# A change to a kernel

A Trainium2 kernel in raw Bass. Each change is traced through the code before it is run; then its result is given, and at the end why.

## The inputs

From the reference program:

~~~python
kernel_name = 'mk_gnn_resnorm_d4_gnn_r16_9bc49c'
~~~

The reference program's inputs, by name, type and shape:

~~~text
x: float32 [3125, 128]
src: int32 [50000]
dst: int32 [50000]
edge_attr_128: float32 [50000, 128]
edge_weight: float32 [50000]
L0_gnn_W1: float32 [128, 128]
L0_gnn_b1: float32 [128]
L0_gnn_W2: float32 [128, 128]
L0_gnn_b2: float32 [128]
L0_gnn_W3: float32 [128, 128]
L0_gnn_b3: float32 [128]
L1_gnn_weight_l: float32 [128, 128]
L1_gnn_weight_r: float32 [128, 128]
L1_gnn_att: float32 [1, 4, 32]
L1_gnn_bias: float32 [128]
L2_gnn_W_f: float32 [384, 128]
L2_gnn_b_f: float32 [128]
L2_gnn_W_s: float32 [384, 128]
L2_gnn_b_s: float32 [128]
L3_gnn_conv_W: float32 [10, 128, 128]
L3_gnn_conv_b: float32 [10, 128]
L3_gnn_ln_g: float32 [10, 128]
L3_gnn_ln_b: float32 [10, 128]
L3_gnn_res_W: float32 [128, 128]
L3_gnn_res_b: float32 [128]
L3_gnn_res_g: float32 [128]
L3_gnn_res_beta: float32 [128]
~~~

## The kernel

This version passes the check below. Parts that the changes do not touch are left out, as marked.

~~~python
import numpy as np
import concourse.bass as bass
from concourse import mybir
F32 = mybir.dt.float32
I32 = mybir.dt.int32
BF16 = mybir.dt.bfloat16
F32R = mybir.dt.float32r
ALU = mybir.AluOpType
ACT = mybir.ActivationFunctionType
AX = mybir.AxisListType
N = 3125
E = 50000
D = 128
T = 125
# ... lines 15 to 48 left out
def dram_scratch(nc):
    return {
        "edges": nc.dram_tensor("edge_list", [E + 128, 4], F32).ap(),
        "adj": nc.dram_tensor("adjacency", [NSP, 128, NS, BW], F32).ap(),
        "dinv": nc.dram_tensor("dinv_row", [N], F32).ap(),
        "h_r": nc.dram_tensor("gat_source_rows", [N, D], F32).ap(),
        "pair_dst": nc.dram_tensor("pair_dst_rows", [KP, 128], BF16).ap(),
        "breaks": nc.dram_tensor("segment_break_rows", [4, KP, 128], BF16).ap(),
        "p_src": nc.dram_tensor("gate_source_rows", [N, 2 * D], F32).ap(),
# ... lines 58 to 92 left out
def edge_lanes(nc, c, d, x_src, x_dst, x_w, x, columns):
    from contextlib import ExitStack
    with ExitStack() as ctx:
# ... lines 96 to 111 left out
        place = sb("own_place", [128, GC])
# ... lines 113 to 134 left out
        earlier = c["dinv_b"][:, 2560:2688]
# ... lines 136 to 150 left out
        (s_ld, s_ls, s_lw, s_pad, s_el, s_st, s_ask, s_thr, s_self, s_mask, s_wp, s_v, s_bl, s_cn, s_sr, s_sz, s_ex, s_sm, s_of, s_sh, s_bg,
# ... lines 152 to 166 left out
        def _(act):
# ... lines 168 to 171 left out
            for q in range(NXQ):
                n = min(4, NS - 4 * q)
                act.wait_ge(s_xt, q + 1)
                nc.scalar.copy(c["x_t"][:, :].rearrange("f (p c) -> f c p", c=NS)[:, 4 * q:4 * q + n, :], p_t[:, q % GC, 0:n, 0:T]).then_inc(s_xc, 1)
            for k in range(GC):
                act.wait_ge(s_lt, k + 1)
                nc.scalar.copy(c["lane_words"][:, :, k * 128:(k + 1) * 128], p_t[:, k, 0:3, :]).then_inc(s_tab, 1)
        @block.gpsimd
        def _(pool):
# ... lines 181 to 190 left out
            g.tensor_copy(place[:, :], own_i[:, :]).then_inc(s_self, 1)
# ... lines 192 to 219 left out
        def _(pe):
# ... lines 221 to 235 left out
            pe.wait_ge(s_ex, 1)
# ... lines 237 to 252 left out
        def _(dve):
# ... lines 254 to 262 left out
            o.link(vec.tensor_scalar(wraps[:, :], place[:, :], float(TURN), -float(NSP * GB), ALU.is_ge, ALU.mult))
            o.link(vec.scalar_tensor_tensor(group[:, :], place[:, :], float(HELD * GB), wraps[:, :], ALU.add, ALU.add))
            o.link(vec.tensor_scalar(own[:, 0, :], group[:, :], float(G), None, ALU.mult))
            vec.tensor_scalar(own[:, 1, :], group[:, :], float(NS * G), None, ALU.mult)
            o.link(vec.tensor_tensor(node[:, 0, :, :], node[:, 1, :, :], own[:, 0, :].unsqueeze(2).to_broadcast([128, GC, G]), ALU.add))
# ... lines 268 to 292 left out
            vec.tensor_scalar(ind[:, :, :], ind[:, :, :], -1.0, None, ALU.is_equal).then_inc(s_bg, 1)
# ... lines 294 to 300 left out
            vec.tensor_tensor(extra[:, :], more[:, :], final[:, :], ALU.add).then_inc(s_ex, 1)
# ... lines 302 to 314 left out
def build_adjacency(nc, c, d, stage, ly):
    from contextlib import ExitStack
    with ExitStack() as ctx:
# ... lines 318 to 344 left out
        (s_p, s_oh, s_mm, s_ev, s_om, s_oo, s_omm, s_oc, s_od, s_blk, s_loc, s_dg, s_xs, s_xp, s_xl, s_xv,
# ... lines 346 to 357 left out
        def _(pool):
# ... lines 359 to 367 left out
            for b in range(NSP):
                lo, hi = bounds(pool, b)
                with pool.Fori(lo, hi) as i:
# ... lines 371 to 373 left out
                    g.tensor_scalar(xohr[:, 0:T], c["ramp"][:, 0:T], more[:, 0:1], None, ALU.is_equal)
                    wait_alone(pool, c, s_loc, i + 1)
                    g.tensor_scalar(xcell[:, :], c["ramp"][:, 0:CELLS], local[:, 0:1], more[:, 2:3], ALU.is_equal, ALU.mult).then_inc(s_oo, 1)
        @block.vector
        def _(dve):
# ... lines 379 to 392 left out
            for n, (b, j, u) in enumerate(units):
# ... lines 394 to 396 left out
                if n not in byact:
                    vec.tensor_tensor(ohr[:, k, 0:m, 0:T], c["ramp"][:, 0:T].unsqueeze(1).to_broadcast([128, m, T]),
                                      tab[:, 0, g0:g0 + m].unsqueeze(2).to_broadcast([128, m, T]), ALU.is_equal)
                for q, g in enumerate(u):
                    i = vec.tensor_scalar(cell[:, k, q, :], c["ramp"][:, 0:CELLS], tab[:, 1, g:g + 1], tab[:, 2, g:g + 1], ALU.is_equal, ALU.mult)
                i.then_inc(s_oh, 1)
# ... lines 403 to 429 left out
        def _(pe):
# ... lines 431 to 443 left out
            for n, (b, j, u) in enumerate(units):
                pe.wait_ge(s_oh, n + 1)
# ... lines 446 to 470 left out
        def _(act):
# ... lines 472 to 483 left out
            def extras(b):
                lo, hi = bounds(act, b)
                with act.Fori(lo, hi) as i:
                    wait_alone(act, c, s_omm, i + 2)
                    wait_alone(act, c, s_od, i + 1)
                    nc.scalar.copy(xsum[:, :], xacc[:, 0:CELLS]).then_inc(s_oc, 1)
# ... lines 490 to 492 left out
            for n, (b, j, u) in enumerate(units):
# ... lines 494 to 498 left out
                nc.scalar.copy(stage[:, slot[b], :, at:at + m * G].rearrange("p s (q j) -> p s q j", j=G),
# ... lines 500 to 508 left out
            nc.scalar.copy(c["dinv_rows"][:, :], p_r).then_inc(s_c, 1)
# ... lines 510 to 526 left out
def shared_tensors(nc):
    def sb(name, shape, dt=F32):
        return nc.alloc_sbuf_tensor(name, shape, dt)
    return {
# ... lines 531 to 534 left out
        "pair_src": sb("pair_src", [128, KP], I32), "pair_dst": sb("pair_dst_local", [128, KP]),
# ... lines 536 to 558 left out
PQ = 4
KP = NU + NS - 1
KP += -KP % 32
NPB = KP // PQ
# ... lines 563 to 565 left out
class EdgePath:
# ... lines 567 to 576 left out
        self.after = sb("pairs_up_to_tile", [NS - 1, 1])
# ... lines 578 to 595 left out
    def loads(self, act):
        cut, mid = 128 * 128 * (UTL - 1), 128 * (E // 128)
        act.wait_ge(self.s_pad, 1)
        for row, x, sem in ((self.dst_i, self.x_dst, self.s_ld), (self.src_i, self.x_src, self.s_ls)):
            act.dma_start(row[:, 0:UTL - 1, :], x[0:cut].rearrange("(t p e) -> p t e", p=128, e=128)).then_inc(sem, 16)
            act.dma_start(row[0:FULL, UTL - 1, :], x[cut:mid].rearrange("(p e) -> p e", e=128)).then_inc(sem, 16)
            act.dma_start(row[FULL:FULL + 1, UTL - 1, 0:LAST], x[mid:E].unsqueeze(0)).then_inc(sem, 16)
    def stores(self, act, n):
        if n == 9:
            act.wait_ge(self.s_tc, 1)
            act.dma_start(self.d["pair_dst"].rearrange("(a k) e -> k a e", a=4), self.dstt[:, :, :]).then_inc(self.s_st, 16)
# ... lines 607 to 635 left out
    def tensor(self, pe, n):
# ... lines 637 to 655 left out
        if n == 7:
            pe.wait_ge(self.s_dl, 2)
            for a in range(4):
                m = nc.tensor.transpose(ps[0:KC, 1, a * 128:(a + 1) * 128], c["pair_dst"][:, a * KC:(a + 1) * KC], c["ident"][:, :])
            m.then_inc(self.s_tr, 1)
            pe.wait_ge(self.s_sh, 1)
            for w, k in enumerate((2, 0)):
                nc.tensor.matmul(ps[:, k, 0:KP], self.step[:, w, :], c["pair_dst"][:, :], start=True, stop=False)
                o, i = ((1, KP), (0, KP - 1)) if w == 0 else ((0, KP - 1), (1, KP))
                m = nc.tensor.matmul(ps[:, k, o[0]:o[1]], self.edge[:, w, :], c["pair_dst"][:, i[0]:i[1]], start=False, stop=True)
# ... lines 666 to 680 left out
    def vector(self, dve, n):
        c, ps, vec, breaks = self.c, self.ps, self.nc.vector, self.breaks
# ... lines 683 to 695 left out
        if n == 4:
            dve.wait_ge(self.s_gr, 1)
            self.o.link(vec.tensor_tensor(self.unit[:, :], c["ramp"][:, 0:KP], ps[:, 1, 0:KP], ALU.subtract))
            for t in range(UTL):
                i = vec.tensor_scalar(self.pick[:, t, :], self.unit[:, :], self.lanes[:, t:t + 1], None, ALU.is_equal)
# ... lines 701 to 705 left out
        if n == 6:
            dve.wait_ge(self.s_pd, 1)
            vec.tensor_tensor(c["pair_dst"][:, :], ps[:, 2, 0:KP], self.shift[:, :], ALU.subtract).then_inc(self.s_dl, 1)
            dve.wait_ge(self.s_pr, 1)
            vec.tensor_copy(c["pair_src"][:, :], ps[:, 0, 0:KP]).then_inc(self.s_dl, 1)
        if n == 8:
# ... lines 712 to 714 left out
            for w, k in enumerate((2, 0)):
                vec.tensor_tensor(self.differs[:, w, :], ps[:, k, 0:KP], c["pair_dst"][:, :], ALU.not_equal).then_inc(self.s_bm, 1)
# ... lines 717 to 736 left out
class Layers:
# ... lines 738 to 751 left out
    def take_weights(self):
        self.s_w = self.c["sems"].take(self.tag + "_weights_loaded")
# ... lines 754 to 763 left out
    def load_layer(self, eng, l):
        eng.dma_start(self.w[:, l, :], self.weights[l]).then_inc(self.s_w, 16)
        for r, v in enumerate(self.vectors):
            eng.dma_start(self.rows[r * self.L + l:r * self.L + l + 1, :], v[l].unsqueeze(0)).then_inc(self.s_w, 16)
# ... lines 768 to 781 left out
class NormTail:
    def __init__(self, nc, c, ctx, tag, other, work):
# ... lines 784 to 788 left out
        (self.s_t, self.s_c, self.s_sq, self.s_vr, self.s_ln, self.s_dv, self.s_o, self.s_e) = (c["sems"].take(f"{tag}_{n}") for n in (
# ... lines 790 to 802 left out
    def scalar(self, act, j):
# ... lines 804 to 812 left out
        self.nc.scalar.activation(sq, self.variance[:, 0:n], ACT.Ln, bias=self.eps[:, 0:1]).then_inc(self.s_ln, 1)
        act.wait_ge(self.s_ln, j + 1)
# ... lines 815 to 822 left out
class NormHead:
    def __init__(self, nc, c, tag):
        self.nc, self.c = nc, c
        (self.s_t, self.s_c, self.s_sq, self.s_vr, self.s_ln, self.s_dv, self.s_o) = (c["sems"].take(f"{tag}_{n}") for n in (
# ... lines 827 to 835 left out
    def tensor_variance(self, pe, j):
        n = SPANS[j][1]
        pe.wait_ge(self.s_sq, j + 1)
        if j >= 2:
            pe.wait_ge(self.s_ln, j - 1)
# ... lines 841 to 847 left out
    def scalar_deviation(self, act, j):
        sq = self.sq[j % 2][:, 0:SPANS[j][1]]
        act.wait_ge(self.s_vr, j + 1)
        self.nc.scalar.activation(sq, self.variance[j % 2][:, 0:SPANS[j][1]], ACT.Ln, bias=self.eps[:, 0:1]).then_inc(self.s_ln, 1)
        act.wait_ge(self.s_ln, j + 1)
# ... lines 853 to 862 left out
class NodesNorm:
    def __init__(self, nc, c, ctx, other, out):
# ... lines 865 to 872 left out
        (self.s_t, self.s_tt, self.s_m, self.s_c, self.s_sq, self.s_v, self.s_ln, self.s_dv, self.s_o) = (c["sems"].take(f"out_{n}") for n in (
# ... lines 874 to 889 left out
    def scalar(self, act, j):
# ... lines 891 to 898 left out
        self.nc.scalar.activation(self.scale[:, j % 2, 0:k], self.spread[:, j % 2, 0:k], ACT.Ln, bias=self.eps[0:T, 0:1], scale=1.0 / D).then_inc(self.s_ln, 1)
        act.wait_ge(self.s_ln, j + 1)
# ... lines 901 to 904 left out
    def vector(self, dve, j):
        rows, turned, k = self.tiles(j)
        vec = self.nc.vector
# ... lines 908 to 912 left out
        vec.scalar_tensor_tensor(rows, self.total[:, j % 2, 0:k].unsqueeze(2).to_broadcast([T, k, D]), -1.0 / D, turned, ALU.mult, ALU.add).then_inc(self.s_c, 1)
        dve.wait_ge(self.s_sq, j + 1)
        if j >= 2:
            dve.wait_ge(self.s_ln, j - 1)
        vec.tensor_reduce(self.spread[:, j % 2, 0:k], self.sq[:, 0:k, :], AX.X, ALU.add).then_inc(self.s_v, 1)
        dve.wait_ge(self.s_dv, j + 1)
        vec.tensor_tensor(rows, rows, self.scale[:, j % 2, 0:k].unsqueeze(2).to_broadcast([T, k, D]), ALU.mult).then_inc(self.s_o, 1)
# ... lines 920 to 926 left out
class TablesTail:
    def __init__(self, nc, c, d, ctx, norm, weights, rows, room, path):
# ... lines 929 to 934 left out
        self.s_w, self.s_m, self.s_p, self.s_r, self.s_c = (c["sems"].take("gat_" + n) for n in (
# ... lines 936 to 939 left out
    def load(self, eng):
        for k, w in enumerate(self.weights):
            eng.dma_start(self.w[:, k * D:(k + 1) * D], w).then_inc(self.s_w, 16)
    def tensor(self, pe, j):
        if j == 0:
            pe.wait_ge(self.s_w, 32)
# ... lines 946 to 952 left out
    def scalar(self, act, j):
        s0, n = READY[j][0], len(READY[j])
        act.wait_ge(self.s_m, 2 * j + 1)
        self.nc.scalar.copy(self.rows[:, 0, s0:s0 + n, :], self.target[:, 0:n, :]).then_inc(self.s_p, 1)
        for p in (1, 2):
            act.wait_ge(self.s_r, 2 * j + p)
            self.nc.scalar.copy(self.rows[:, p, s0:s0 + n, :], self.rest[:, 0:n, :]).then_inc(self.s_p, 1)
# ... lines 960 to 976 left out
class Residual:
    FROM, EVERY = 8, 3
    def __init__(self, nc, c, ctx, l):
# ... lines 980 to 985 left out
        (self.s_y, self.s_sq, self.s_vr, self.s_ln, self.s_dv, self.s_nm, self.s_o, self.s_x) = (c["sems"].take("identity_" + n) for n in (
# ... lines 987 to 1014 left out
    def scalar_deviation(self, act, n):
        k = self.at(n)
        if k is not None:
            sq = self.sq[:, 0:SPANS[k][1]]
            act.wait_ge(self.s_vr, k + 1)
            self.nc.scalar.activation(sq, self.variance[:, 0:SPANS[k][1]], ACT.Ln, bias=self.eps[:, 0:1]).then_inc(self.s_ln, 1)
            act.wait_ge(self.s_ln, k + 1)
# ... lines 1022 to 1040 left out
def gcn_layers(nc, c, d, ly, tail, path=None, branch=None, nodes=None, tables=None, head=None):
# ... lines 1042 to 1044 left out
    with ExitStack() as ctx:
# ... lines 1046 to 1065 left out
        (s_hm, s_hs, s_bs, s_br, s_cs, s_vt, s_bm, s_vec, s_sq, s_vr, s_dv, s_nm, s_ln, s_out, s_e) = (
# ... lines 1067 to 1080 left out
        def _(sp):
            if tables is not None:
                sp.wait_ge(c["dinv_stored"], 16)
                sp.dma_start(c["dinv_b"][:, :], d["dinv"].unsqueeze(0).to_broadcast([128, N])).then_inc(c["dinv_loaded"], 16)
# ... lines 1085 to 1105 left out
        def _(pe):
            if head is None:
                pe.wait_ge(ly.s_w, ly.loads)
# ... lines 1109 to 1191 left out
        def _(act):
# ... lines 1193 to 1205 left out
            for n, (l, b, c0, cols) in enumerate(blocks):
# ... lines 1207 to 1225 left out
                nc.scalar.activation(sq[:, 0:cols], mp[:, 1, 0:cols], ACT.Ln, bias=eps[:, 0:1]).then_inc(s_ln, 1)
                act.wait_ge(s_ln, n + 1)
# ... lines 1228 to 1235 left out
        def _(dve):
# ... lines 1237 to 1240 left out
            if head is None:
                dve.wait_ge(ly.s_w, ly.loads)
# ... lines 1243 to 1245 left out
            if norm:
# ... lines 1247 to 1250 left out
                vec.tensor_tensor(w[:, :, :], w[:, :, :], wm[:, 1, :].unsqueeze(2).to_broadcast([128, L, D]), ALU.subtract).then_inc(s_cs, 1)
# ... lines 1252 to 1256 left out
            def scale(l, b):
# ... lines 1258 to 1260 left out
                vec.tensor_tensor(h[l % 2][:, s0:s0 + k, :], hp[0:T, m % 2, 0:k, :],
                                  c["dinv_n"][:, s0:s0 + k].unsqueeze(2).to_broadcast([T, k, D]), ALU.mult).then_inc(s_hs, 1)
# ... lines 1263 to 1312 left out
def four(nc, eng, table, b, top):
    return nc.values_load_multi_w_load_instructions(
        table[0:1, b * PQ:(b + 1) * PQ], engines=(eng.engine,), min_val=0, max_val=top,
        skip_runtime_bounds_check_because="a pair's tile is a count of NS - 1 comparisons, its unit the pair's place less that count")[1]
# ... lines 1317 to 1322 left out
def attention(nc, c, d, att, rows, acc, meanwhile):
    from contextlib import ExitStack
    with ExitStack() as ctx:
# ... lines 1326 to 1359 left out
        msg = sb("messages", [128, 2, PQ, HEADS, HW])
# ... lines 1361 to 1366 left out
        names = ("inputs_loaded", "passes_ready", "att_ready", "first_spread", "first_ready", "sums_cleared", "onehot_t", "distance", "onehot",
                 "terms_sum", "terms_sloped", "terms", "scores", "scores_copied", "scores_turned", "max_so_far", "lane_max", "ends_turned", "ends_copied", "ends_run", "beside",
                 "change", "change_guarded", "side_turned", "side_copied", "left_max", "max", "less_max", "share", "share_spread", "scale",
                 "weights_by_lane", "weights", "weights_copied", "messages", "pair_sums", "rescaled", "node_sums", "halves_added")
        (s_in, s_ps, s_at, s_fs, s_fr, s_cl, s_oht, s_far, s_oh, s_z, s_lo, s_u, s_s, s_sc, s_T, s_up, s_lt, s_r, s_rc, s_rn, s_bd,
         s_fl, s_dp, s_c, s_cc, s_hf, s_tp, s_d, s_k, s_kk, s_sl, s_x, s_w, s_wc, s_msg, s_A, s_rs, s_O, s_hv) = (c["sems"].take("att_" + n) for n in names)
# ... lines 1373 to 1379 left out
        LATE, AHEAD = NPB + 2 - BEHIND, 2
# ... lines 1381 to 1383 left out
        def _(pool):
            for b in range(NPB):
                if b >= HOLD:
                    pool.wait_ge(s_msg, b - HOLD + 1)
# ... lines 1388 to 1390 left out
            for b in range(NPB - HOLD, NPB):
                pool.wait_ge(s_g[b % HOLD], 16 * PQ * (b // HOLD + 1))
            for s0, n in GROUPS:
                pool.wait_ge(s_O, min(NU + s0 + n, KP))
# ... lines 1395 to 1397 left out
        def _(sp):
            with nc.allow_non_contiguous_dma(reason="one value to a partition"):
                sp.dma_start(att_c[:, :], att.rearrange("o h f -> (h f) o")).then_inc(s_in, 16)
            for b in range(NPB):
# ... lines 1402 to 1410 left out
                if b >= 4:
                    sp.wait_ge(s_oht, b - 3)
                sp.dma_start(dr[:, k, :], d["pair_dst"][b * PQ:(b + 1) * PQ, :].rearrange("k e -> (k e)").unsqueeze(0).to_broadcast([T, L])
                             ).then_inc(s_dr[k], 16)
            for b in range(NPB - 4, NPB):
# ... lines 1416 to 1419 left out
        def _(pe):
            def terms(b):
                tile = four(nc, pe, c["pair_tile"], b, NS - 1)
                pe.wait_ge(s_oht, b + 1)
# ... lines 1424 to 1432 left out
                m.then_inc(s_z, 1)
# ... lines 1434 to 1456 left out
            def weights(s):
# ... lines 1458 to 1463 left out
                nc.tensor.transpose(p_w[:, 0:NL], wt[:, :], c["ident"][0:NL, 0:NL]).then_inc(s_w, 1)
            def scatter(b):
                pe.wait_ge(s_msg, b + 1)
                pe.wait_ge(s_oh, b + 1)
                if b >= LATE:
                    pe.wait_ge(s_O, PQ * (b - 1))
                elif b >= 1:
                    pe.wait_ge(s_O, PQ * b)
# ... lines 1472 to 1474 left out
                m.then_inc(s_A, 1)
            nc.tensor.matmul(p_x[0:T, 0:NSB], c["ones"][0:1, 0:T], c["pair_dst"][0:1, 0:KP:SB], start=True, stop=True).then_inc(s_fs, 1)
            pe.wait_ge(s_at, 1)
            pe.wait_ge(s_fr, 2)
            for i in range(NPB + BEHIND + 1):
# ... lines 1480 to 1483 left out
                if 2 <= i <= NPB + 1:
# ... lines 1485 to 1491 left out
                if i < NPB:
                    terms(i)
        @block.scalar
        def _(act):
            nc.scalar.preload_act_table_set(LOG_EXP)
            def copy_weights(b):
                act.wait_ge(s_w, b // PER_SB + 1)
                if b >= 2:
                    act.wait_ge(s_A, b - 1)
                r = b % PER_SB * PQ
                nc.scalar.copy(msg[:, b % 2, :, :, HF:HW].rearrange("p q h o -> p q (h o)"), p_w[:, 0:NL].rearrange("p (h j) -> p j h", h=HEADS)[:, r:r + PQ, :]
                               ).then_inc(s_wc, 1)
            def onehots(b):
                if b >= 1:
                    act.wait_ge(s_oh, b)
                for q in range(PQ):
                    k = b * PQ + q
                    i = nc.scalar.activation(far[:, q, :], c["ramp"][:, 0:T], ACT.Abs, bias=c["pair_dst"][:, k:k + 1], scale=-1.0)
                i.then_inc(s_far, 1)
                act.wait_ge(s_far, b + 1)
                if b >= 4:
                    act.wait_ge(s_A, b - 3)
                nc.scalar.activation(oh[:, b % 4, :, :], far[:, :, :], ACT.Relu, bias=1.0, scale=-1.0).then_inc(s_oh, 1)
            def sloped(b):
                act.wait_ge(s_z, b + 1)
# ... lines 1517 to 1519 left out
            def copy_scores(s):
# ... lines 1521 to 1523 left out
                nc.scalar.copy(sc_e[:, :], p_s[:, s % 2, 0:NL]).then_inc(s_sc, 1)
            def copy_ends(s):
                act.wait_ge(s_r, s + 1)
                if s >= 1:
                    act.wait_ge(s_dp, s)
                    nc.scalar.copy(ends[:, 0, :, 0:1], run[:, (s - 1) % 2, 0:NE].rearrange("o (h j) -> o h j", h=HEADS)[:, :, SB:SB + 1])
                nc.scalar.copy(ends[:, 0, :, 1:SB + 1], p_r[:, 0:NL].rearrange("o (h j) -> o h j", h=HEADS))
                nc.scalar.copy(ends[:, 1, :, 0:SB], p_r[:, NL:2 * NL].rearrange("o (h j) -> o h j", h=HEADS)).then_inc(s_rc, 1)
# ... lines 1532 to 1536 left out
            def exponents(s):
                act.wait_ge(s_d, s + 1)
                if s >= 1:
                    act.wait_ge(s_w, s)
                nc.scalar.activation(wt[:, :], df[:, :], ACT.Exp).then_inc(s_x, 1)
            nc.scalar.activation(acc[:, :, :, :].rearrange("r w s f -> r (w s f)"), c["ramp"][0:T, 0:1].to_broadcast([T, 2 * NS * SW]), ACT.Copy, scale=0.0
                                 ).then_inc(s_cl, 1)
            act.wait_ge(s_ps, 1)
            for i in range(NPB + BEHIND):
# ... lines 1546 to 1551 left out
                if 1 <= i <= NPB:
# ... lines 1553 to 1557 left out
                if 0 <= i - BEHIND + AHEAD < NPB:
                    onehots(i - BEHIND + AHEAD)
            nc.scalar.activation(c["h_t"][:, :], c["ramp"][:, 0:1].to_broadcast([128, N]), ACT.Copy, scale=0.0)
        @block.vector
        def _(dve):
# ... lines 1563 to 1566 left out
            for w, o in ((0, 1), (1, 0)):
                i = vec.tensor_copy(passes[:, :, w, :, o:o + SB], c["lane_passes"][0:1, w, :].rearrange("o (s j) -> o s j", j=SB).unsqueeze(2).to_broadcast([1, NSB, HEADS, SB]))
# ... lines 1569 to 1571 left out
            vec.tensor_scalar(first[:, :], p_x[0:T, 0:NSB], c["lane"][0:T, 0:1], None, ALU.is_equal).then_inc(s_fr, 1)
# ... lines 1573 to 1576 left out
            def onehots_t(b):
                dve.wait_ge(s_dr[b % 4], 16 * (b // 4 + 1))
                if b >= 2:
                    dve.wait_ge(s_z, b - 1)
                vec.tensor_scalar(oht[:, b % 2, :], dr[:, b % 4, :], c["lane"][0:T, 0:1], None, ALU.is_equal).then_inc(s_oht, 1)
# ... lines 1582 to 1624 left out
            def carried(s):
# ... lines 1626 to 1628 left out
                vec.scalar_tensor_tensor(scale[:, :], p_k, first[:, s:s + 1], others[:, s:s + 1].to_broadcast([T, HEADS]), ALU.mult, ALU.add).then_inc(s_sl, 1)
            def message(b):
                dve.wait_ge(s_wc, b + 1)
                vec.tensor_tensor(msg[:, b % 2, :, :, 0:HF], xj[:, b % HOLD, :, :].rearrange("p q (h f) -> p q h f", h=HEADS),
                                  msg[:, b % 2, :, :, HF:HW].to_broadcast([128, PQ, HEADS, HF]), ALU.mult).then_inc(s_msg, 1)
            def merge(b):
                tile = four(nc, dve, c["pair_tile"], b, NS - 1)
                s = b // PER_SB
                dve.wait_ge(s_A, b + 1)
                carries = b % PER_SB == 0 and b
                if carries:
                    dve.wait_ge(s_sl, s + 1)
                    dve.wait_ge(s_O, PQ * b)
                    for w in range(2):
                        heads = acc[:, w, bass.ds(tile[0], 1), :].rearrange("r o (h f) -> r (o h) f", h=HEADS)
                        vec.tensor_tensor(heads, heads, scale[:, :].unsqueeze(2).to_broadcast([T, HEADS, HW]), ALU.mult).then_inc(s_rs, 1)
                for q in range(PQ):
                    k = b * PQ + q
                    dve.wait_ge(s_O, k - 1) if k >= 2 else dve.wait_ge(s_cl, 1)
# ... lines 1648 to 1650 left out
                    vec.tensor_tensor(o, o, sums(b)[0:T, q // 2, (q % 2) * SW:(q % 2 + 1) * SW], ALU.add).then_inc(s_O, 1)
            onehots_t(0)
            for i in range(NPB + BEHIND + 1):
                if BEHIND <= i < NPB + BEHIND:
                    message(i - BEHIND)
                if 1 <= i <= NPB:
# ... lines 1657 to 1661 left out
                if i + 1 < NPB:
# ... lines 1663 to 1668 left out
                    merge(i - BEHIND - 1)
class Bridge:
    def __init__(self, nc, c, ctx):
        sb, _ = scope(nc, ctx)
        self.w = sb("gate_node_weights", [128, 2, 2 * D])
        self.bias = sb("gate_bias", [T, 2 * D])
        self.att_bias = sb("attention_bias", [128, 1])
        self.s_w, self.s_n = (c["sems"].take("bridge_" + n) for n in ("weights_loaded", "weights_negated"))
    def load(self, eng, nc, w_f, w_s, b_f, b_s, att_bias):
        for t in range(2):
            eng.dma_start(self.w[:, t, 0:D], w_f[t * D:(t + 1) * D, :]).then_inc(self.s_w, 16)
            eng.dma_start(self.w[:, t, D:2 * D], w_s[t * D:(t + 1) * D, :]).then_inc(self.s_w, 16)
        eng.dma_start(self.bias[:, 0:D], b_f.unsqueeze(0).to_broadcast([T, D])).then_inc(self.s_w, 16)
        eng.dma_start(self.bias[:, D:2 * D], b_s.unsqueeze(0).to_broadcast([T, D])).then_inc(self.s_w, 16)
        with nc.allow_non_contiguous_dma(reason="one value to a partition"):
            eng.dma_start(self.att_bias[:, :], att_bias.unsqueeze(1)).then_inc(self.s_w, 16)
    LOADS = 16 * 7
GROUPS = [(s, min(4, NS - s)) for s in range(0, NS, 4)]
def bridge_and_gate(nc, c, d, br, acc, rows, ea, w_f, w_s, ly, room):
    from contextlib import ExitStack
    with ExitStack() as ctx:
        sb, pb = scope(nc, ctx)
        HW, W, NG_ = HF + 1, 2 * D, len(GROUPS)
        near, wide = room
        out = near[0:T, 0:2 * 4 * W].rearrange("r (k s f) -> r k s f", k=2, s=4)
        y = near[0:T, 8 * W:8 * W + 8 * D].rearrange("r (k s f) -> r k s f", k=2, s=4)
        t = near[:, 8 * W + 8 * D:8 * W + 8 * D + 2 * CW].rearrange("f (k c) -> f k c", k=2)
        we = sb("edge_weights", [128, W])
        xj = near[:, 0:4 * PQ * W].rearrange("p (k q f) -> p k q f", k=4, q=PQ)
        e_n = sb("edge_features", [128, 4, PQ, D])
        e_t = sb("edge_features_t", [128, 2, PQ * 128])
        dr = sb("gate_node_rows", [T, 4, PQ * 128], BF16)
        oh = sb("gate_node_onehot", [128, 4, PQ, T])
        oht = sb("gate_node_onehot_t", [T, 2, PQ * 128], BF16)
        z = wide[:, N:N + 2 * PQ * W].rearrange("p (k q f) -> p k q f", k=2, q=PQ)
        ab = sb("gate_core_abs", [128, PQ, W])
        sp_ = sb("gate_core_softplus", [128, PQ, W])
        msg = sb("gate_messages", [128, 2, PQ, D])
        odd = wide[:, 0:N]
        den = sb("weight_sum", [T, 2, 4, HEADS])
        inv = sb("weight_sum_inverse", [T, 2, 4, HEADS])
        sq = sb("norm1_squares", [128, 2, CW])
        eps = sb("norm1_eps", [128, 1])
        full = sb("gate_target_full", [T, 3, 4, W])
        banks = pb("gate_banks", [128, 8, 512])
        CORES = 3
        p_t = banks[:, 0, :].rearrange("f (k r) -> f k r", k=4)
        p_v = banks[:, 1, :]
        p_c = banks[:, 2:4, :]
        p_src = [banks[0:T, k:k + 2, :].rearrange("r a (b f) -> r (a b) f", b=2) for k in (4, 6)]
        p_tgt = [p_src[1], p_src[0]]
# ... lines 1720 to 1725 stand in the diff
            return p_z[:, b % CORES, 0, :].rearrange("p (q f) -> p q f", q=PQ)
        names = ("eps_ready", "sums_guarded", "sums_inverse", "tiles_normed", "tiles_turned", "sum_ready", "centred", "squares_ready", "variance_ready",
                 "log_ready", "deviation_ready", "out", "targets_multiplied", "sources_multiplied", "sources_biased", "first_part", "rest", "second_part",
                 "third_part")
        (s_e, s_sg, s_si, s_y, s_tt, s_t, s_c, s_sq, s_vr, s_l1, s_dv, s_o, s_mt, s_ms, s_sc, s_p0, s_r, s_p1, s_p2) = (
# ... lines 1731 to 1738 stand in the diff
        s_dr = [c["sems"].take(f"gate_node_rows_loaded_{k}") for k in range(4)]
        block = ctx.enter_context(nc.Block())
        def there(g):
            return 0 <= g < NG_
        def store(queue, g):
            s0, n = GROUPS[g]
            queue.wait_ge(s_sc, g + 1)
            queue.dma_start(d["p_src"][s0 * T:(s0 + n) * T, :].rearrange("(s r) f -> r s f", r=T), stage[g % 4][:, 0:n, :]).then_inc(s_st[g % 4], 16)
        @block.gpsimd
        def _(pool):
            pool.wait_ge(s_y, NG_)
            nc.gpsimd.memset(odd[:, :], 0.0).then_inc(s_cl, 1)
            for k in range(4):
                pool.wait_ge(s_st[k], 16 * len(range(k, NG_, 4)))
            for b in range(NPB):
                if b >= 4:
                    pool.wait_ge(s_zr, b - 3)
                for q in range(PQ):
                    pool.indirect_dma_start(xj[:, b % 4, q, :], None, d["p_src"],
                                            bass.IndirectOffsetOnAxis(ap=c["pair_src"][:, b * PQ + q:b * PQ + q + 1], axis=0)).then_inc(s_g[b % 4], 16)
            for b in range(NPB - 4, NPB):
                pool.wait_ge(s_g[b % 4], 16 * PQ * (b // 4 + 1))
        @block.sync
        def _(sp):
            def edges(b):
                k = b % 4
                if b >= 4:
                    sp.wait_ge(s_oht, b - 3)
                sp.dma_start(dr[:, k, :], d["pair_dst"][b * PQ:(b + 1) * PQ, :].rearrange("k e -> (k e)").unsqueeze(0).to_broadcast([T, PQ * 128])
                             ).then_inc(s_dr[k], 16)
                first = four(nc, sp, c["pair_edge"], b, E + EB - 128)
                if b >= 4:
                    sp.wait_ge(s_eT, b - 3)
                for q in range(PQ):
                    sp.dma_start(e_n[:, k, q, :], ea[bass.ds(first[q], 128), :]).then_inc(s_ed[k], 16)
            sp.dma_start(we[:, 0:D], w_f[2 * D:3 * D, :]).then_inc(s_w, 16)
            sp.dma_start(we[:, D:W], w_s[2 * D:3 * D, :]).then_inc(s_w, 16)
            for b in range(4):
                edges(b)
            for g in range(0, NG_, 2):
                store(sp, g)
            for b in range(4, NPB):
                edges(b)
                if 0 <= b - LAYERS_AT < ly.L:
                    ly.load_layer(sp, b - LAYERS_AT)
            sp.wait_ge(ly.s_w, ly.loads)
            for b in range(NPB - 4, NPB):
                sp.wait_ge(s_ed[b % 4], 16 * PQ * (b // 4 + 1))
                sp.wait_ge(s_dr[b % 4], 16 * (b // 4 + 1))
        @block.tensor
        def _(pe):
# ... lines 1790 to 1824 left out
                for k in range(n):
                    m = nc.tensor.matmul(p_tgt[g % 2][:, k, :], c["x_t"][:, (s0 + k) * T:(s0 + k + 1) * T], br.w[:, 0, :], start=True, stop=True)
                m.then_inc(s_mt, 1)
            def transposes(b):
                pe.wait_ge(s_ed[b % 4], 16 * PQ * (b // 4 + 1))
                if b >= 1:
                    pe.wait_ge(s_et, b)
                for q in range(PQ):
                    m = nc.tensor.transpose(p_e[:, q * 128:(q + 1) * 128], e_n[:, b % 4, q, :], c["ident"][:, :])
                m.then_inc(s_eT, 1)
            def core(b):
                tile = four(nc, pe, c["pair_tile"], b, NS - 1)
                pe.wait_ge(s_et, b + 1)
                pe.wait_ge(s_oht, b + 1)
                if b < NG_:
                    pe.wait_ge(s_p2, b + 1)
                if b in (1, 2):
                    pe.wait_ge(s_r, NG_ - 2 + b)
                if b >= CORES:
                    pe.wait_ge(s_msg, b - CORES + 1)
                for q in range(PQ):
                    o = p_z[:, b % CORES, q // 2, (q % 2) * W:(q % 2 + 1) * W]
                    nc.tensor.matmul(o, e_t[:, b % 2, q * 128:(q + 1) * 128], we[:, :], start=True, stop=False)
                    for p in range(PARTS):
                        m = nc.tensor.matmul(o, oht[:, b % 2, q * 128:(q + 1) * 128], rows[:, p, bass.ds(tile[q], 1), :].rearrange("r o f -> r (o f)"),
                                             start=False, stop=p == PARTS - 1)
                m.then_inc(s_z, 1)
            def scatter(b):
                pe.wait_ge(s_msg, b + 1)
                if b >= 1:
                    pe.wait_ge(s_O, PQ * b)
                for q in range(PQ):
                    m = nc.tensor.matmul(p_a[:, q * T:(q + 1) * T], msg[:, b % 2, q, :], oh[:, b % 4, q, :], start=True, stop=True)
                m.then_inc(s_A, 1)
            turn(0)
            for i in range(NG_ + 2):
                if there(i):
                    center(i)
                if there(i + 1):
                    turn(i + 1)
                if i == 2:
                    pe.wait_ge(br.s_n, 2)
                if there(i - 2):
                    sources(i - 2)
                if there(i):
                    variance(i)
            for g in range(NG_):
                targets(g)
                if g in (2, 3):
                    transposes(g - 2)
# ... lines 1875 to 1884 stand in the diff
        @block.scalar
        def _(act):
            nc.scalar.preload_act_table_set(LOG_EXP)
            def squares(g):
                cols = GROUPS[g][1] * T
                act.wait_ge(s_c, g + 1)
                if g >= 2:
                    act.wait_ge(s_o, g - 1)
                nc.scalar.activation(sq[:, g % 2, 0:cols], p_c[:, g % 2, 0:cols], ACT.Square).then_inc(s_sq, 1)
            def deviation(g):
                cols = GROUPS[g][1] * T
                act.wait_ge(s_vr, g + 1)
                nc.scalar.activation(sq[:, g % 2, 0:cols], p_v[:, 0:cols], ACT.Ln, bias=eps[:, 0:1]).then_inc(s_l1, 1)
                act.wait_ge(s_l1, g + 1)
                nc.scalar.activation(sq[:, g % 2, 0:cols], sq[:, g % 2, 0:cols], ACT.Exp, scale=-0.5).then_inc(s_dv, 1)
            def first_part(g):
                s0, n = GROUPS[g]
                act.wait_ge(s_mt, g + 1)
                nc.scalar.copy(rows[:, 0, s0:s0 + n, :], p_tgt[g % 2][:, 0:n, :]).then_inc(s_p0, 1)
            def second_part(g):
# ... lines 1905 to 1910 stand in the diff
                    act.wait_ge(s_z, b - 1)
                nc.scalar.copy(e_t[:, b % 2, :], p_e[:, :]).then_inc(s_et, 1)
# ... lines 1913 to 1918 stand in the diff
                    squares(i)
                if there(i - 3) and (i - 3) % 2:
                    store(act, i - 3)
                if there(i):
                    deviation(i)
            for g in range(NG_ + 1):
                if there(g):
                    first_part(g)
                if there(g - 1):
                    second_part(g - 1)
                if g in (3, 4):
                    copy_edges(g - 3)
            for b in range(NPB):
                act.wait_ge(s_zr, b + 1)
# ... lines 1933 to 1946 stand in the diff
            vec = nc.vector
            vec.memset(eps[:, :], EPS).then_inc(s_e, 1)
            def normed(g):
                s0, n = GROUPS[g]
                a = acc[:, 0, s0:s0 + n, :].rearrange("r s (h f) -> r s h f", h=HEADS)
                vec.tensor_scalar(den[:, g % 2, 0:n, :], a[:, :, :, HF:HW].rearrange("r s h o -> r s (h o)"), 1e-16, None, ALU.max).then_inc(s_sg, 1)
                dve.wait_ge(s_sg, g + 1)
                vec.reciprocal(inv[:, g % 2, 0:n, :], den[:, g % 2, 0:n, :]).then_inc(s_si, 1)
                dve.wait_ge(s_si, g + 1)
                if g >= 2:
                    dve.wait_ge(s_tt, g - 1)
                vec.tensor_tensor(y[:, g % 2, 0:n, :].rearrange("r s (h f) -> r (s h) f", h=HEADS), a[:, :, :, 0:HF].rearrange("r s h f -> r (s h) f"),
                                  inv[:, g % 2, 0:n, :].rearrange("r s h -> r (s h)").unsqueeze(2).to_broadcast([T, n * HEADS, HF]), ALU.mult).then_inc(s_y, 1)
            def added(g):
                s0, n = GROUPS[g]
                dve.wait_ge(s_tt, g + 1)
                if g >= 2:
                    dve.wait_ge(s_c, g - 1)
                vec.scalar_tensor_tensor(t[:, g % 2, 0:n * T].rearrange("f (s r) -> f s r", r=T), p_t[:, 0:n, 0:T], br.att_bias[:, 0:1],
                                         c["x_t"][:, s0 * T:(s0 + n) * T].rearrange("f (s r) -> f s r", r=T), ALU.add, ALU.add).then_inc(s_t, 1)
            def scaled(g):
                s0, n = GROUPS[g]
                dve.wait_ge(s_dv, g + 1)
                vec.tensor_tensor(c["x_t"][:, s0 * T:(s0 + n) * T], p_c[:, g % 2, 0:n * T], sq[:, g % 2, 0:n * T], ALU.mult).then_inc(s_o, 1)
            def biased(g):
                n = GROUPS[g][1]
                dve.wait_ge(s_ms, g + 1)
                if g >= 4:
                    dve.wait_ge(s_st[g % 4], 16)
                vec.tensor_tensor(stage[g % 4][:, 0:n, :], p_src[g % 2][:, 0:n, :], br.bias[:, :].unsqueeze(1).to_broadcast([T, n, W]), ALU.add).then_inc(s_sc, 1)
            def rest(g):
                s0, n = GROUPS[g]
                dve.wait_ge(s_p0, g + 1)
                if g >= 3:
                    dve.wait_ge(s_p2, g - 2)
                vec.tensor_tensor(full[:, g % 3, 0:n, :], p_tgt[g % 2][:, 0:n, :], rows[:, 0, s0:s0 + n, :], ALU.subtract).then_inc(s_r, 1)
            def third_part(g):
                s0, n = GROUPS[g]
                dve.wait_ge(s_p1, g + 1)
                vec.tensor_tensor(rows[:, 2, s0:s0 + n, :], full[:, g % 3, 0:n, :], rows[:, 1, s0:s0 + n, :], ALU.subtract).then_inc(s_p2, 1)
            def onehots(b):
                dve.wait_ge(s_dr[b % 4], 16 * (b // 4 + 1))
                if b >= 2:
                    dve.wait_ge(s_z, b - 1)
# ... lines 1991 to 1998 stand in the diff
                if b >= 2:
                    dve.wait_ge(s_sp, b - 1)
                vec.tensor_tensor(z[:, b % 2, :, :], core_of(b), xj[:, b % 4, :, :], ALU.add).then_inc(s_zr, 1)
            def softplus(b):
                dve.wait_ge(s_ln, b + 1)
                if b >= 1:
                    dve.wait_ge(s_msg, b)
                vec.scalar_tensor_tensor(sp_[:, :, :], z[:, b % 2, :, :], 0.0, core_of(b), ALU.max, ALU.add).then_inc(s_sp, 1)
            def message(b):
                dve.wait_ge(s_gt, b + 1)
                dve.wait_ge(s_oh, b + 1)
                if b >= 2:
                    dve.wait_ge(s_A, b - 1)
                vec.tensor_tensor(msg[:, b % 2, :, :], gate_of(b), sp_[:, :, D:W], ALU.mult).then_inc(s_msg, 1)
            def merge(b):
                node = four(nc, dve, c["pair_node"], b, N - T)
                dve.wait_ge(s_A, b + 1)
                for q in range(PQ):
                    k = b * PQ + q
                    dve.wait_ge(s_O, k - 1) if k >= 2 else dve.wait_ge(s_cl, 1)
                    o = (odd if q % 2 else c["h_t"])[:, bass.ds(node[q], T)]
                    vec.tensor_tensor(o, o, p_a[:, q * T:(q + 1) * T], ALU.add).then_inc(s_O, 1)
                for j, (c0, n) in enumerate(SPANS):
                    if DONE[j] == b:
                        dve.wait_ge(s_O, PQ * (b + 1))
                        cols = slice(c0, c0 + n)
                        vec.tensor_tensor(c["h_t"][:, cols], c["h_t"][:, cols], odd[:, cols], ALU.add).then_inc(s_fin, 1)
                        dve.wait_ge(s_fin, j + 1)
            normed(0)
            normed(1)
            for i in range(NG_ + 3):
                if there(i):
                    added(i)
                if there(i + 2):
                    normed(i + 2)
                if i == 0:
                    dve.wait_ge(br.s_w, br.LOADS)
                    vec.tensor_scalar(br.w[:, :, 0:D], br.w[:, :, 0:D], -1.0, None, ALU.mult).then_inc(br.s_n, 1)
                    vec.tensor_scalar(br.bias[:, 0:D], br.bias[:, 0:D], -1.0, None, ALU.mult).then_inc(br.s_n, 1)
                if i == 3:
                    dve.wait_ge(br.s_n, 2)
                if there(i - 3):
                    biased(i - 3)
                if there(i - 1):
                    scaled(i - 1)
                if i == 3:
                    dve.wait_ge(s_w, 32)
                    vec.tensor_scalar(we[:, 0:D], we[:, 0:D], -1.0, None, ALU.mult).then_inc(s_wn, 1)
                if i in (7, 8):
                    onehots(i - 7)
            for g in range(NG_ + 1):
                if there(g):
                    rest(g)
                if there(g - 1):
                    third_part(g - 1)
            add(0)
            for b in range(NPB):
                if b >= 1:
                    softplus(b - 1)
                if b + 2 < NPB:
                    onehots(b + 2)
                if b >= 1:
                    message(b - 1)
                if b + 1 < NPB:
                    add(b + 1)
                if b >= 1:
                    merge(b - 1)
            softplus(NPB - 1)
            message(NPB - 1)
            merge(NPB - 1)
def graph_network(nc, a, out):
    from contextlib import ExitStack
    c = shared_tensors(nc)
    c["sems"].begin(c)
    d = dram_scratch(nc)
    constants(nc, c)
    c["adj_stored"] = [c["sems"].take(f"adjacency_columns_stored_{k}") for k in range(2)]
    c["dinv_loaded"], c["dinv_stored"] = c["sems"].take("dinv_loaded"), c["sems"].take("dinv_stored")
    L = a["L3_gnn_conv_W"].shape[0]
    deep = {n: [a["L3_gnn_" + n][l] for l in range(L)] for n in ("conv_W", "conv_b", "ln_g", "ln_b")}
    layers, middle = ExitStack(), ExitStack()
    lz = Layers(nc, c, layers, "deep", deep["conv_W"] + [a["L3_gnn_res_W"]], [deep["conv_b"] + [a["L3_gnn_res_b"]], deep["ln_g"] + [a["L3_gnn_res_g"]],
                                                                              deep["ln_b"] + [a["L3_gnn_res_beta"]]], True)
    near = middle.enter_context(nc.sbuf_tensor("near_room", [128, PARTS * NS * D // 2], F32))
    rows = near[0:T, :].bitcast(BF16).rearrange("r (p s f) -> r p s f", p=PARTS, s=NS)
    with ExitStack() as held:
        sb, _ = scope(nc, held)
        columns = sb("adjacency_columns", [128, 2, NS, BW])
        c["dinv_rows"] = sb("dinv_rows", [NS, T])
        ly = Layers(nc, c, held, "gcn", [a[f"L0_gnn_W{i}"] for i in (1, 2, 3)], [[a[f"L0_gnn_b{i}"] for i in (1, 2, 3)]], False, columns)
        with ExitStack() as ctx:
            sb, _ = scope(nc, ctx)
            c["degree_parts"] = sb("degree_parts", [NS, NSP * BW])
            c["lane_words"] = sb("lane_words", [128, 3, 128 * GC])
            c["extra_bounds"] = sb("extra_bounds", [1, NSP + 1], I32)
            c["extra_cells"] = sb("extra_cells", [128, UO])
            c["extra_column"] = sb("extra_column", [1, UO], I32)
            c["extra_first"] = sb("extra_first", [1, UO], I32)
            c["extra_edge_step"] = sb("extra_edge_step", [128, GC])
            c["group_begun"] = sb("group_begun", [128, GC, UO])
            c["group_steps"] = sb("group_steps", [128, GC, 128])
            edge_lanes(nc, c, d, a["src"], a["dst"], a["edge_weight"], a["x"], columns)
            build_adjacency(nc, c, d, columns, ly)
        path = EdgePath(nc, c, d, held, a["src"], a["dst"], near)
        norm = NormTail(nc, c, held, "norm0", c["x_t"], path.work)
        gcn_layers(nc, c, d, ly, norm, path=path, tables=TablesTail(nc, c, d, held, norm, (a["L1_gnn_weight_l"], a["L1_gnn_weight_r"]), rows, near, path))
    c["sems"].end()
    wf, ws = a["L2_gnn_W_f"], a["L2_gnn_W_s"]
    with middle:
        sb, _ = scope(nc, middle)
        wide = sb("wide_room", [128, 2 * NS * HEADS * (HF + 1)])
        acc = wide[0:T, :].rearrange("r (w s f) -> r w s f", w=2, s=NS)
        br = Bridge(nc, c, middle)
        attention(nc, c, d, a["L1_gnn_att"], rows, acc,
                  lambda sp: br.load(sp, nc, wf, ws, a["L2_gnn_b_f"], a["L2_gnn_b_s"], a["L1_gnn_bias"]))
        target = sb("gate_target_rows", [T, PARTS, NS, 2 * D], BF16)
        lz.take_weights()
        bridge_and_gate(nc, c, d, br, acc, target, a["edge_attr_128"], wf, ws, lz, (near, wide))
    c["sems"].end()
    with layers as ctx:
# ... lines 2119 to 2143 left out
~~~

## The check

Each version is built for the chip and then run in the instruction-level simulator with its race detector on. The run must end, and the outputs must be finite and agree with the reference within bounds. A version can fail by a data race, a semaphore race, a deadlock, NaN or inf, wrong values, a read of memory that it has not written, or a refusal by the build. The simulator fills memory that was never written with NaN and refuses most reads of bytes that still belong to an earlier tile.

## Change 1, to the kernel above

~~~diff
--- before.py
+++ after.py
@@ -1720,6 +1720,8 @@
         stage = [out[:, 0, :, :], out[:, 1, :, :], ab[0:T, :, :], sp_[0:T, :, :]]
         p_e, p_a = banks[:, 0, :], banks[:, 1, :]
         p_z = banks[:, 2:8, :].rearrange("p (k a) c -> p k a c", k=CORES)
+        def places(b):
+            return banks[:, 1, PQ * T + b % 3 * PQ:PQ * T + (b % 3 + 1) * PQ]
         def core_of(b):
             return p_z[:, b % CORES, :, :].rearrange("p a (b f) -> p (a b) f", b=2)
         def gate_of(b):
@@ -1731,8 +1733,9 @@
             c["sems"].take("bridge_" + n) for n in names)
         s_st = [c["sems"].take(f"bridge_sources_stored_{k}") for k in range(4)]
         names = ("weights_loaded", "weights_negated", "sums_cleared", "onehot", "onehot_t", "edge_t", "edge_t_copied",
-                 "core_sum", "core_sum_read", "core_abs", "core_exp", "log", "softplus", "gate", "messages", "pair_sums", "node_sums", "columns_summed")
-        (s_w, s_wn, s_cl, s_oh, s_oht, s_eT, s_et, s_z, s_zr, s_ab, s_ex, s_ln, s_sp, s_gt, s_msg, s_A, s_O, s_fin) = (
+                 "core_sum", "core_sum_read", "core_abs", "core_exp", "log", "softplus", "gate", "messages", "pair_sums", "node_sums", "columns_summed",
+                 "places_copied")
+        (s_w, s_wn, s_cl, s_oh, s_oht, s_eT, s_et, s_z, s_zr, s_ab, s_ex, s_ln, s_sp, s_gt, s_msg, s_A, s_O, s_fin, s_pl) = (
             c["sems"].take("gate_" + n) for n in names)
         s_g = [c["sems"].take(f"gate_sources_gathered_{k}") for k in range(4)]
         s_ed = [c["sems"].take(f"gate_edges_loaded_{k}") for k in range(4)]
@@ -1875,10 +1878,10 @@
             pe.wait_ge(s_wn, 1)
             core(0)
             for b in range(NPB):
+                if b + 2 < NPB:
+                    transposes(b + 2)
                 if b + 1 < NPB:
                     core(b + 1)
-                if b + 2 < NPB:
-                    transposes(b + 2)
                 if b >= 1:
                     scatter(b - 1)
             scatter(NPB - 1)
@@ -1905,6 +1908,10 @@
                 s0, n = GROUPS[g]
                 act.wait_ge(s_r, g + 1)
                 nc.scalar.copy(rows[:, 1, s0:s0 + n, :], full[:, g % 3, 0:n, :]).then_inc(s_p1, 1)
+            def copy_places(b):
+                if b >= 3:
+                    act.wait_ge(s_oh, b - 2)
+                nc.scalar.copy(places(b), c["pair_dst"][:, b * PQ:(b + 1) * PQ]).then_inc(s_pl, 1)
             def copy_edges(b):
                 act.wait_ge(s_eT, b + 1)
                 if b >= 2:
@@ -1913,6 +1920,8 @@
             def gate(b):
                 act.wait_ge(s_sp, b + 1)
                 nc.scalar.activation(gate_of(b), sp_[:, :, 0:D], ACT.Exp, scale=-1.0).then_inc(s_gt, 1)
+            for b in range(3):
+                copy_places(b)
             act.wait_ge(s_e, 1)
             for i in range(NG_ + 3):
                 if there(i):
@@ -1933,14 +1942,16 @@
                 if b >= 1:
                     act.wait_ge(s_ln, b)
                 nc.scalar.activation(ab[:, :, :], z[:, b % 2, :, :], ACT.Abs).then_inc(s_ab, 1)
+                if b + 2 < NPB:
+                    copy_edges(b + 2)
+                if b + 3 < NPB:
+                    copy_places(b + 3)
                 if b >= 1:
                     gate(b - 1)
                 act.wait_ge(s_ab, b + 1)
                 nc.scalar.activation(ab[:, :, :], ab[:, :, :], ACT.Exp, scale=-1.0).then_inc(s_ex, 1)
                 act.wait_ge(s_ex, b + 1)
                 nc.scalar.activation(core_of(b), ab[:, :, :], ACT.Ln, bias=1.0).then_inc(s_ln, 1)
-                if b + 2 < NPB:
-                    copy_edges(b + 2)
             gate(NPB - 1)
         @block.vector
         def _(dve):
@@ -1991,8 +2002,9 @@
                 vec.tensor_scalar(oht[:, b % 2, :], dr[:, b % 4, :], c["lane"][0:T, 0:1], None, ALU.is_equal).then_inc(s_oht, 1)
                 if b >= 4:
                     dve.wait_ge(s_A, b - 3)
+                dve.wait_ge(s_pl, b + 1)
                 vec.tensor_tensor(oh[:, b % 4, :, :], c["ramp"][:, 0:T].unsqueeze(1).to_broadcast([128, PQ, T]),
-                                  c["pair_dst"][:, b * PQ:(b + 1) * PQ].unsqueeze(2).to_broadcast([128, PQ, T]), ALU.is_equal).then_inc(s_oh, 1)
+                                  places(b).unsqueeze(2).to_broadcast([128, PQ, T]), ALU.is_equal).then_inc(s_oh, 1)
             def add(b):
                 dve.wait_ge(s_z, b + 1)
                 dve.wait_ge(s_g[b % 4], 16 * PQ * (b // 4 + 1))
~~~

### Trace

1. The hunks, in order.
 - Hunk 1 adds `places(b)`: bank 1, columns `PQ*T + b%3*PQ` onward, four fp32 columns.
 - Hunk 2 adds semaphore `s_pl` ("places_copied"): 19 names and 19 targets.
 - Hunk 3 moves PE `transposes(b + 2)` ahead of `core(b + 1)`.
 - Hunk 4 adds ACT `copy_places(b)`: reads SBUF `pair_dst`, writes bank 1.
 - Hunk 5 calls it for b = 0, 1, 2 before `act.wait_ge(s_e, 1)`.
 - Hunk 6 moves `copy_edges(b + 2)` to just after Abs and adds `copy_places(b + 3)` there, before `gate(b - 1)`.
 - Hunk 7 makes DVE `onehots` wait on `s_pl` and read `places(b)` from PSUM instead of SBUF.

2. Bounds and legality. PQ*T = 500. Slots 0, 1 and 2 cover columns 500-503, 504-507 and 508-511, so bank 1 is exactly filled. `p_a` uses columns 0-499 and `p_v` at most 4*125 = 500 columns. There is no byte overlap. `banks` is declared with the default F32, so the ACT write is 4-byte, as the Trainium skill's PSUM page requires. The DVE instruction has one SBUF input (`ramp`) and one PSUM input, which that page allows. Operand legality closes.

3. Do matmuls in bank 1 destroy the places? `scatter` writes with `start=True`. Only the written bits of the bank are cleared. Data outside the written columns stays readable, and no accumulation relies on columns 500-511. This closes.

4. Slot reuse and first writes. `copy_places(0..2)` fill all three slots. `copy_places(3)` waits `s_oh` 1, so `onehots(0)` has read slot 0. For a middle trip, `copy_places(10)` waits `s_oh` 8, so `onehots(7)` has read slot 1. The reader `onehots(10)` waits `s_pl` 11. The last call is `copy_places(NPB - 1)` from trip NPB-4, and the last `onehots(NPB - 1)` waits `s_pl` NPB. Every byte has its writer first.

5. Start phase in bank 1. NS = 25 (3125/125), so NG_ = 7. The three ACT copies precede `squares(0)` on ACT's FIFO. The PE variance uses squares made after them. DVE `onehots(0)` runs at i = 7 after `scaled(6)`, which waited `s_dv` 7. ACT has then finished reading `p_v` for group 6, and PE has finished writing it. `onehots(1)` follows. No party touches bank 1 between that point and trip 0. This closes.

6. Deadlock question, trip b = 5.
 - ACT `copy_edges(7)` waits `s_eT` 8 from PE `transposes(7)`, now first in PE trip 5. It needs `s_et` 7 (`copy_edges(6)`, ACT trip 4) and lies behind `scatter(3)`.
 - `scatter(3)` needs `s_msg` 4, from `message(3)`, which needs `s_gt` 4. `gate(3)` is in ACT trip 4. It also needs `s_O` 12 from `merge(2)`. All are earlier.
 - `copy_edges(7)` also waits `s_z` 6 from `core(5)`, PE trip 4.
 - `copy_places(8)` waits `s_oh` 6 from `onehots(5)`, DVE trip 3.
 - DVE `onehots(7)` waits `s_pl` 8, from `copy_places(7)` in ACT trip 4.
 - In trip 0, `copy_edges(2)` waits `s_eT` 3 from `transposes(2)`, which needs `s_et` 2 from the prologue. `onehots(2)` needs `s_pl` 3, also from the prologue.
 No cycle. In the last trips both guards use the same `b + 2 < NPB` on PE and ACT, so the counts match.

7. Bytes of the moved calls. `transposes(b + 2)` overwrites `p_e` after `s_et` b+2, when the copy for b+1 is done. `copy_edges(b + 2)` overwrites `e_t[b%2]` after `s_z` b+1, when `core(b)` has read it. `core(b + 1)` reads the other slot. This closes.

8. PE against the others in bank 1, trip 5. Can ACT `copy_places(8)` meet a scatter? It follows `copy_edges(7)`, which saw `s_eT` 8. The Trainium skill's TensorE page says MATMULs complete in program order, so `scatter(3)` is complete. `scatter(4)` waits `s_msg` 5, hence `gate(4)`, which comes after `copy_places(8)` on ACT's FIFO. Ordered both ways. Against DVE: `onehots(7)` precedes `message(4)`, which releases `scatter(4)`. `merge(4)` waits `s_A` 5, and the next `onehots(8)` follows that merge. Ordered.

9. ACT write against DVE read in bank 1: does anything order `copy_places(8)` with `merge(3)`? DVE trip 4 is `softplus(3)`, `onehots(6)`, `message(3)`, `add(5)`, `merge(3)`. ACT trip 5 opens with `act.wait_ge(s_zr, b + 1)`, value 6, fired by `add(5)` before the merge. Its remaining waits are `s_ln` 5 (ACT itself), `s_eT` 8 (PE after `scatter(3)`), `s_z` 6, and `s_oh` 6 (`onehots(5)`, DVE trip 3). None follows an increment of `merge(3)`. `merge(3)` waits `s_A` 4 and `s_O`, neither after `copy_places(8)`. So `vec.tensor_tensor(o, o, p_a[...])` reads bank 1, all 128 partitions, unordered with ACT's `nc.scalar.copy(places(b), ...)` into bank 1, all 128 partitions.

10. Likewise `onehots(b + 2)` with `copy_places(b + 3)`. In trip 0, `onehots(2)` waits `s_pl` 3 and `s_z` 1, and runs after `add(0)`. ACT's `copy_places(3)` waits `s_oh` 1, already met by `onehots(0)`. Bytes differ (508-511 against 500-503), but the bank and quadrants are the same, and neither side waits for the other. Timewise, Abs over 1024 elements and `copy_edges(2)` stand in front of the copy, so the two may miss each other in one schedule. The missing order remains.

11. Does a shared bank with distinct columns matter? The Trainium skill's PSUM page states that ScalarE and VectorE accesses to one bank and quadrant at once raise a collision, disjoint columns included, and that it must be guarded by bank. Step 8 shows PE is kept apart in this way; ACT and DVE are not. Before the change ACT made no access to bank 1 in this loop, so the exposure is new.

12. Weighing. Values, slots, counts, legality and progress all close. The surviving fault is the unordered ACT write and DVE read in PSUM bank 1, first in trip 0 with `onehots(2)` and then on each trip with `merge(b - 2)`. Detection depends on whether the check judges banks by ordering or only by an actual overlap in time, and the delay of Abs and `copy_edges` leaves room for a clean run. The forecast is a PSUM bank conflict, with moderate confidence.

Verdict before the run: it fails with a data race (chance of passing: 42 in 100).

### Result

The version failed with a data race.

~~~text
PsumBankConflict: PSUM bank conflict (core 0): Activation WRITE(gate_banks) and the earlier DVE READ(gate_banks) both use PSUM bank 1, partitions 0-31, and nothing orders them: the earlier instruction is DVE instruction #2003 and engine Activation is only synchronized with DVE instructions through #2001.
Prior Instruction I-46393 : DVE TensorTensor wait:S[gate_places_copied]>=3 out=[dt.float32@gate_node_onehot_set+1000:[[2000, 128], [1, 500]]] in=[dt.float32@ramp_set:[[640, 128], [0, 4], [1, 125]], dt.float32@gate_banks_set+1020:[[4096, 128], [1, 4], [0, 125]]] op=AluOpType.is_equal  update:S[gate_onehot]++1
Current Instruction I-44810 : ACT TensorCopy wait:S[gate_onehot]>=1 out=[dt.float32@gate_banks_set+1012:[[4096, 128], [1, 4]]] in=[dt.float32@pair_dst_local_set+12:[[416, 128], [1, 4]]]  update:S[gate_places_copied]++1
~~~

## Trying a fix

Step 10 found this: DVE #2003 is `onehots(2)`, reading at 1020 after `gate_places_copied` 3; Activation's `copy_places(3)` writes at 1012 after only `gate_onehot` 1, knowing DVE through #2001. The copy must wait for the preceding `onehots`, which also closes step 9.

~~~diff
--- before.py
+++ after.py
@@ -1911,5 +1911,5 @@
             def copy_places(b):
                 if b >= 3:
-                    act.wait_ge(s_oh, b - 2)
+                    act.wait_ge(s_oh, b)
                 nc.scalar.copy(places(b), c["pair_dst"][:, b * PQ:(b + 1) * PQ]).then_inc(s_pl, 1)
             def copy_edges(b):
~~~

In trip b, `copy_places(b + 3)` now follows `onehots(b + 2)`, hence `merge(b - 2)` on DVE's queue. `merge(b - 1)` follows `message(b - 1)`, which waits for `gate(b - 1)`, behind the copy; `onehots(b + 3)` waits on `s_pl`. Both sides close. The longer wait risks deadlock, but `onehots(b + 2)` needs only ACT's trip b - 1 and PE's trip b - 1. A fault hidden in left-out lines remains possible. Chance of passing: 88 in 100.

The patched version passed the check.

The pass confirms the one-line wait as a cure; the patched version was not run on a chip. All of the change stays, but `gate(b - 1)` now stands behind `onehots(b + 2)`, and after the first three copies the three slots hold at most one unread set at a time. "needs only" is false: `onehots` also waits for `s_dr`. "Must wait" is too strong: the copy could come first, if that `onehots` waited for it and the copy waited for `merge(b - 2)`. Another place: call `copy_places(b + 2)` after a wait for `s_sp` b, before `gate(b - 1)`, from trip 1, in place of the patched call; this was not run.

## Why change 1 failed

The old guard protected a slot's bytes, while the rule, from the Trainium skill's PSUM page, goes by bank and quadrant: different engines must be ordered there. Before the change `onehots` took `pair_dst` from SBUF, so in this loop only `scatter` and `merge` used bank 1, ordered by `s_A` and `s_O`. By that page, accesses that overlap in time collide on a chip too, with disjoint columns, and can give wrong data.

The trace in hindsight. Step 10 decided it: the pair it names is the reported one.

Step 12 is false in "then on each trip with `merge(b - 2)`". In trip 1 that would be `merge(-1)`, which does not exist; that pairing runs from trip 2 to trip NPB-4, the last with a copy.

Step 5's claims about the variance matmuls rest on left-out lines. The result settles step 12's doubt: the message says "nothing orders them", so ordering is judged.

Step 9's pair, `merge(3)` against `copy_places(8)`, was not reported, but by the code it was equally unordered. In the patched version `copy_places(8)` waits for `onehots(7)`, which follows `merge(3)` on DVE.

To carry over. When a small scratch area is placed in the spare columns of a PSUM bank, check each new access against every other engine's access to that bank and quadrant, not just against readers of the same slot.
